# A change to a kernel

A Trainium2 kernel in raw Bass. Each change is traced through the code before it is run; then its result is given, and at the end why.

## The inputs

From the reference program:

~~~python
kernel_name = 'mk_adaln_d2_jaxref_r8_31ac50'
~~~

The reference program's inputs, by name, type and shape:

~~~text
L0_attn_q: float32 [8, 256, 128]
L0_attn_W_query: float32 [16, 128, 8]
L0_attn_W_key: float32 [16, 128, 8]
L0_attn_W_val: float32 [16, 128, 8]
L0_attn_W_out: float32 [16, 8, 128]
L0_ffn_gate_w: float32 [32, 128]
L0_ffn_expert_gate: float32 [32, 64, 128]
L0_ffn_expert_up: float32 [32, 64, 128]
L0_ffn_expert_down: float32 [32, 128, 64]
L0_ffn_shared_gate_w: float32 [64, 128]
L0_ffn_shared_up_w: float32 [64, 128]
L0_ffn_shared_down_w: float32 [128, 64]
L0_c: float32 [8, 128]
L0_wmod: float32 [128, 768]
L1_attn_Wqkv: float32 [128, 384]
L1_attn_bqkv: float32 [384]
L1_attn_Wln: float32 [128, 128]
L1_attn_bln: float32 [128]
L1_ffn_gamma_x: float32 [128]
L1_ffn_gamma_slot: float32 [128]
L1_ffn_slot_embeds: float32 [8, 64, 128]
L1_ffn_w1: float32 [128, 512]
L1_ffn_w2: float32 [512, 128]
L1_c: float32 [8, 128]
L1_wmod: float32 [128, 768]
~~~

## The kernel

This version passes the check below. Parts that the changes do not touch are left out, as marked.

~~~python
from contextlib import ExitStack
import numpy as np
import concourse.bass as bass
from concourse import mybir
F32 = mybir.dt.float32
F32R = mybir.dt.float32r
ALU = mybir.AluOpType
ACT = mybir.ActivationFunctionType
AX = mybir.AxisListType
P = 128
B, S, D = 8, 256, 128
TB = S // P
TILES = B * TB
H, DK = 16, 8
HB = 4
HG = H // HB
STACK = P // HB
M_ROW = 3 * DK
E, I = 32, 64
# ... lines 20 to 22 left out
SB = 2
N2 = SB * S
SLOTS = 512
SC = SLOTS // P
# ... lines 27 to 29 left out
ATTN_SCALE = float(1.0 / np.sqrt(DK))
L0A, L0F, L1A, L1F = range(4)
# ... lines 32 to 38 left out
def norm_vector_stats(nc, dve, s, name, x_tiles, stats, mv, n):
    k = len(x_tiles)
    for t, x in enumerate(x_tiles):
        nc.vector.bn_stats(stats[:, t, :], x).then_inc(s[name + "_stats"], 1)
    nc.vector.drain()
    for t in range(k):
        nc.vector.bn_aggr(mv[:, t, :], stats[:, t, :]).then_inc(s[name + "_mv"], 1)
# ... lines 46 to 51 left out
def norm_vector_apply(nc, dve, s, name, x_tiles, mv, rstd, h0, n):
    dve.wait_ge(s[name + "_rstd"], n + 1)
    for t, x in enumerate(x_tiles):
        nc.vector.tensor_scalar(h0[:, t, :], x, mv[:, t, 0:1], rstd[:, t:t + 1],
                                ALU.subtract, ALU.mult).then_inc(s[name + "_h0"], 1)
NORM_SEMS = ["stats", "mv", "veps", "rstd", "h0"]
def network(nc, A, out, phases=4):
    with ExitStack() as ctx:
        def sb(name, shape, dt=F32):
            return ctx.enter_context(nc.sbuf_tensor(name, shape, dt))
        def sems(prefix, names, own=ctx):
# ... lines 63 to 66 left out
        T = {}
        T["x"] = sb("x", [P, TILES, D])
        T["ident"] = sb("ident", [P, P])
        T["ones"] = sb("ones", [P, P])
        T["ones_r"] = sb("ones_r", [P, P], F32R)
        T["mod"] = sb("mod", [P, 4, 3, B])
        T["neg_half"] = sb("neg_half", [P, 8])
        T["half"] = sb("half", [P, 8])
        T["eps"] = sb("eps", [P, 8])
        T["rows"] = sb("rows", [P, 5])
        T["wq"] = sb("wq", [P, H, DK])
# ... lines 78 to 83 stand in the diff
        T["wqk_lo"] = sb("wqk_lo", [P, 2, HG, P], F32R)
        T["gate_t"] = sb("gate_t", [P, E])
        T["gu_hi"] = sb("gu_hi", [P, 2, EP, P], F32R)
        T["gu_lo"] = sb("gu_lo", [P, 2, EP, P], F32R)
        T["down"] = sb("down", [P, EP, P])
        T["sh_hi"] = sb("sh_hi", [P, 2, I], F32R)
        T["sh_lo"] = sb("sh_lo", [P, 2, I], F32R)
        T["sh_down"] = sb("sh_down", [I, P])
        T["sel"] = sb("sel", [2 * E, EP, P], F32R)
        T["wqkv"] = sb("wqkv", [P, 3 * D])
# ... lines 94 to 117 left out
def prepare(nc, ctx, T, A, sb, sems):
    with ExitStack() as own:
        def tmp(name, shape, dt=F32):
            return own.enter_context(nc.sbuf_tensor("p_" + name, shape, dt))
# ... lines 122 to 130 left out
        ct = tmp("ct", [P, 2, B])
        wmod = tmp("wmod", [P, 2, 6 * D])
        slot = tmp("slot", [P, SC, D])
        slot_sq = tmp("slot_sq", [P, SC, D])
        slot_n = tmp("slot_n", [P, SC, D])
        ss = tmp("ss", [P, SC])
# ... lines 137 to 149 stand in the diff
            @block.sync
            def _(sp):
                sp.dma_start(c[:, 0, :], A["L0_c"]).then_inc(s["small"], 16)
                sp.dma_start(c[:, 1, :], A["L1_c"]).then_inc(s["small"], 16)
                sp.dma_start(wmod[:, 0, :], A["L0_wmod"]).then_inc(s["small"], 16)
                sp.dma_start(wmod[:, 1, :], A["L1_wmod"]).then_inc(s["small"], 16)
# ... lines 156 to 161 left out
            def _(pool):
# ... lines 163 to 170 left out
                nc.gpsimd.memset(sel0[:, :, :, :], 0.0).then_inc(s["sel0"], 1)
                pool.wait_ge(s["sel0"], 1)
                nc.gpsimd.affine_select(out=sel0[:, :, :, :], in_=sel0[:, :, :, :], compare_op=ALU.not_equal, fill=1.0,
                                        base=0, pattern=[[-2, EP], [-1, 2], [0, I]], channel_multiplier=1).then_inc(s["sel0"], 1)
                pool.wait_ge(s["sel0"], 2)
                nc.gpsimd.affine_select(out=sel0[:, :, :, :], in_=sel0[:, :, :, :], compare_op=ALU.not_equal, fill=1.0,
# ... lines 177 to 182 stand in the diff
            def _(act):
                act.dma_start(T["rows"][:, :], A["rows"]).then_inc(s["wqkv"], 16)
                act.dma_start(T["wq"][:, :, :], A["L0_attn_W_query"].rearrange("h d k -> d h k")).then_inc(s["wqkv"], 16)
                act.dma_start(T["wk"][:, :, :], A["L0_attn_W_key"].rearrange("h d k -> d h k")).then_inc(s["wqkv"], 16)
                act.dma_start(T["wv"][:, :, :], A["L0_attn_W_val"].rearrange("h d k -> d h k")).then_inc(s["wqkv"], 16)
                act.dma_start(T["wo"][:, :], A["L0_attn_W_out"].rearrange("h k e -> (h k) e")).then_inc(s["wqkv"], 16)
# ... lines 189 to 202 left out
                for n, (k, r) in enumerate(rounds):
                    act.wait_ge(s["tr"], n + 1)
                    if k < 2:
                        nc.scalar.activation(T["gu_hi"][:, k, 4 * r:4 * r + 4, :], ps[n % 4][:, :], ACT.Copy).then_inc(s["hi"], 1)
                    else:
                        nc.scalar.activation(T["down"][:, 4 * r:4 * r + 4, :], ps[n % 4][:, :], ACT.Copy).then_inc(s["fr"], 1)
                act.wait_ge(s["sh_ps"], 1)
# ... lines 210 to 215 stand in the diff
                dve.wait_ge(s["wqkv"], 5 * 16)
                dve.wait_ge(s["stk0"], 2)
                for w, st in ((T["wq"], T["wqs"]), (T["wk"], T["wks"])):
                    for k in range(3):
                        nc.vector.tensor_copy(st[:, :, :, k, :], w[:, :, :].rearrange("p (g i) k -> p g i k", i=HB)).then_inc(s["stk"], 1)
                dve.wait_ge(s["stk"], 6)
                for j, st in enumerate((T["wqs"], T["wks"])):
                    nc.vector.tensor_copy(T["wqk_hi"][:, j, :, :], st.rearrange("p g i c k -> p g (i c k)")).then_inc(s["stkhi"], 1)
                dve.wait_ge(s["stkhi"], 2)
                for j, st in enumerate((T["wqs"], T["wks"])):
                    nc.vector.tensor_tensor(T["wqk_lo"][:, j, :, :], st.rearrange("p g i c k -> p g (i c k)"),
                                            T["wqk_hi"][:, j, :, :].bitcast(F32), ALU.subtract).then_inc(s["stklo"], 1)
# ... lines 228 to 231 left out
                nc.vector.tensor_copy(T["mod"][:, :, 0, :], mod_ps[:, :, 0, :]).then_inc(s["mod"], 1)
                nc.vector.tensor_scalar(T["mod"][:, :, 1, :], mod_ps[:, :, 1, :], 1.0, None, ALU.add).then_inc(s["mod"], 1)
# ... lines 234 to 240 left out
                nc.vector.scalar_tensor_tensor(T["mod"][:, :, 2, :], sgn[:, :, :], -1.0, mag[:, :, :], ALU.add, ALU.mult).then_inc(s["mod"], 1)
# ... lines 242 to 244 left out
                nc.vector.tensor_copy(T["sel"][:, :, :], sel0[:, :, :, :].rearrange("p a j i -> p a (j i)")).then_inc(s["sel"], 1)
# ... lines 246 to 253 left out
                nc.vector.tensor_tensor(T["sh_lo"][:, :, :].rearrange("p a b -> p (a b)"), ps[6][:, 0:2 * I],
                                        T["sh_hi"][:, :, :].bitcast(F32).rearrange("p a b -> p (a b)"), ALU.subtract).then_inc(s["sh_lo"], 1)
                dve.wait_ge(s["l1"], 14 * 16)
                nc.vector.tensor_tensor(slot_sq[:, :, :], slot[:, :, :], slot[:, :, :], ALU.mult).then_inc(s["ssq"], 1)
                dve.wait_ge(s["ssq"], 1)
                nc.vector.tensor_reduce(ss[:, :], slot_sq[:, :, :], AX.X, ALU.add).then_inc(s["ss"], 1)
                dve.wait_ge(s["sn"], 1)
                nc.vector.tensor_scalar(sn[:, :], sn[:, :], 1e-12, float(D) ** -0.5, ALU.max, ALU.mult).then_inc(s["snm"], 1)
# ... lines 262 to 269 left out
            def _(pe):
# ... lines 271 to 273 left out
                    last = nc.tensor.transpose(ps[4][:, l * B:(l + 1) * B], cs[:, l, :], T["ident"][0:B, 0:B])
# ... lines 275 to 292 left out
                        last = nc.tensor.transpose(ps[n % 4][:, q * P:(q + 1) * P], src, T["ident"][:, :])
                    last.then_inc(s["tr"], 1)
                pe.wait_ge(s["l1"], 14 * 16)
                nc.tensor.transpose(ps[6][:, 0:I], shg[:, :], T["ident"][0:I, 0:I])
                nc.tensor.transpose(ps[6][:, I:2 * I], shu[:, :], T["ident"][0:I, 0:I])
                nc.tensor.transpose(ps[6][0:I, 2 * I:2 * I + P], shd[:, :], T["ident"][:, :])
                nc.tensor.transpose(ps[6][:, 2 * I + P:2 * I + P + E], gw[:, :], T["ident"][0:E, 0:E]).then_inc(s["sh_ps"], 1)
                pe.wait_ge(s["slot_n"], 1)
# ... lines 301 to 306 stand in the diff
            return own.enter_context(nc.sbuf_tensor("a_" + name, shape, dt))
        stats = tmp("stats", [P, TB, 6])
        mv = tmp("mv", [P, TB, 2])
        veps = tmp("veps", [P, 8])
        rstd = tmp("rstd", [P, 8])
        h0 = tmp("h0", [P, TB, D])
        ht = tmp("ht", [P, S])
        ht_hi = tmp("ht_hi", [P, S], F32R)
# ... lines 315 to 333 stand in the diff
        ma = own.enter_context(nc.psum_tensor("a_ma", [P, 512], F32))
# ... lines 335 to 521 stand in the diff
            return own.enter_context(nc.sbuf_tensor("e_" + name, shape, dt))
        h2_hi = tmp("h2_hi", [P, B * S], F32R)
        h2_lo = tmp("h2_lo", [P, B * S], F32R)
        ct_r = tmp("ct_r", [2 * E, B * S], F32R)
        score = tmp("score", [P, TILES, E])
# ... lines 527 to 529 left out
def expert_inputs(nc, T, sems, h2_hi, h2_lo, score):
    with ExitStack() as own:
        def tmp(name, shape, dt=F32):
            return own.enter_context(nc.sbuf_tensor("i_" + name, shape, dt))
        stats = tmp("stats", [P, TB, 6])
        mv = tmp("mv", [P, TB, 2])
        veps = tmp("veps", [P, 8])
        rstd = tmp("rstd", [P, 8])
        h0 = tmp("h0", [P, TB, D])
        ht = tmp("ht", [P, S])
# ... lines 540 to 542 left out
        with nc.Block() as block:
# ... lines 544 to 548 left out
            def _(dve):
                with dve.Fori(0, B) as b:
                    xt = [T["x"][:, bass.ds(TB * b + t, 1), :].rearrange("p a d -> p (a d)") for t in range(TB)]
# ... lines 552 to 558 left out
            def _(act):
                with act.Fori(0, B) as b:
                    act.wait_ge(s["ht_ps"], b + 1)
                    act.wait_ge(s["lo"], b)
                    nc.scalar.activation(ht[:, :], hp[:, 0:S], ACT.Identity, scale=T["mod"][:, L0F, 1, bass.ds(b, 1)],
                                         bias=T["mod"][:, L0F, 0, bass.ds(b, 1)]).then_inc(s["ht"], 1)
# ... lines 565 to 575 left out
                        last = nc.tensor.transpose(hp[:, t * P:(t + 1) * P], h0[:, t, :], T["ident"][:, :])
# ... lines 577 to 583 left out
def routing(nc, T, sems, score, ct_r):
    with ExitStack() as own:
        def tmp(name, shape, dt=F32):
            return own.enter_context(nc.sbuf_tensor("r_" + name, shape, dt))
# ... lines 588 to 600 left out
        ps = [own.enter_context(nc.psum_tensor(f"r_ps{i}", [P, 512], F32)) for i in range(4)]
# ... lines 602 to 661 left out
def expert_products(nc, T, sems, h2_hi, h2_lo, ct_r):
    with ExitStack() as own:
        def tmp(name, shape, dt=F32):
            return own.enter_context(nc.sbuf_tensor("x_" + name, shape, dt))
# ... lines 666 to 669 left out
        yts = tmp("yts", [P, N2])
        diag = tmp("diag", [P, SB, P])
# ... lines 672 to 678 left out
        with nc.Block() as block:
            @block.tensor
            def _(pe):
                with pe.Fori(0, B // SB) as q:
                    f0 = NP * q
                    cols = bass.ds(N2 * q, N2)
                    def project(p):
                        m = P if p < EP else I
                        w_hi = [T["gu_hi"][:, j, p, :] if p < EP else T["sh_hi"][:, j, :] for j in range(2)]
                        w_lo = [T["gu_lo"][:, j, p, :] if p < EP else T["sh_lo"][:, j, :] for j in range(2)]
                        if p < 2:
                            pe.wait_ge(s["act"], f0)
                        for j, dst in enumerate((g_ps[p % 2], u_ps[p % 2])):
                            nc.tensor.matmul(dst[0:m, :], w_hi[j], h2_hi[:, cols], start=True, stop=False)
                            nc.tensor.matmul(dst[0:m, :], w_hi[j], h2_lo[:, cols], start=False, stop=False)
                            nc.tensor.matmul(dst[0:m, :], w_lo[j], h2_hi[:, cols], start=False, stop=True).then_inc(s[("g", "u")[j]], 1)
                        if p < EP:
                            nc.tensor.matmul(w_ps[p % 2][:, :], T["sel"][:, p, :], ct_r[:, cols], start=True, stop=True).then_inc(s["u"], 1)
# ... lines 697 to 737 left out
                        nc.vector.tensor_scalar(diag[:, k, :], T["ident"][:, :], T["mod"][:, L0F, 2, bass.ds(SB * q + k, 1)], None,
                                                ALU.mult).then_inc(s["diag"], 1)
# ... lines 740 to 758 left out
def linear_attention(nc, T, sems):
    with ExitStack() as own:
        def tmp(name, shape, dt=F32):
            return own.enter_context(nc.sbuf_tensor("l_" + name, shape, dt))
        NT = TB * SB
        stats = tmp("stats", [P, NT, 6])
        mv = tmp("mv", [P, NT, 2])
        veps = tmp("veps", [P, 8])
        rstd = tmp("rstd", [P, 8])
        h0 = tmp("h0", [P, NT, D])
        ht = tmp("ht", [P, N2])
# ... lines 770 to 791 left out
        yts = tmp("yts", [P, N2])
        diag = tmp("diag", [P, SB, P])
        ht_ps = own.enter_context(nc.psum_tensor("l_ht_ps", [P, 512], F32))
        qk_ps = own.enter_context(nc.psum_tensor("l_qk", [P, NT, 2 * D], F32))
# ... lines 796 to 810 left out
                    nc.gpsimd.tensor_tensor(nq[:, :], n2[:, :], T["half"][:, 0:NT], ALU.pow).then_inc(s["nq"], 1)
                    pool.wait_ge(s["kn"], q + 1)
                    nc.gpsimd.tensor_tensor(knr[:, :], kn[:, :], T["half"][:, 0:SB], ALU.pow).then_inc(s["knr"], 1)
# ... lines 814 to 820 left out
                        nc.vector.tensor_scalar(diag[:, k, :], T["ident"][:, :], T["mod"][:, L1A, 2, bass.ds(SB * q + k, 1)], None,
                                                ALU.mult).then_inc(s["diag"], 1)
# ... lines 823 to 895 left out
                        last = nc.tensor.transpose(ht_ps[:, t * P:(t + 1) * P], h0[:, t, :], T["ident"][:, :])
# ... lines 897 to 899 left out
                        nc.tensor.matmul(qk_ps[:, t, :], ht[:, t * P:(t + 1) * P], T["wqkv"][:, 0:2 * D], start=True, stop=False)
# ... lines 901 to 903 left out
                        nc.tensor.matmul(v_ps[:, t, :], ht[:, t * P:(t + 1) * P], T["wqkv"][:, 2 * D:3 * D], start=True, stop=False)
# ... lines 905 to 919 left out
                        last = nc.tensor.transpose(qt_ps[:, t * P:(t + 1) * P], q2n[:, t, :], T["ident"][:, :])
# ... lines 921 to 925 left out
                        nc.tensor.matmul(z, T["wqkv"][:, 2 * D:3 * D], ht[:, k * S:(k + 1) * S], start=True, stop=False)
# ... lines 927 to 938 left out
        def tmp(name, shape, dt=F32):
            return own.enter_context(nc.sbuf_tensor("s_" + name, shape, dt))
        stats = tmp("stats", [P, TB, 6])
        mv = tmp("mv", [P, TB, 2])
        veps = tmp("veps", [P, 8])
        rstd = tmp("rstd", [P, 8])
        h0 = tmp("h0", [P, TB, D])
        ht = tmp("ht", [P, S])
# ... lines 947 to 987 left out
                    nc.gpsimd.tensor_tensor(norm[:, :], ssum[:, :], T["half"][:, 0:TB], ALU.pow).then_inc(s["norm"], 1)
            @block.vector
            def _(dve):
                nc.vector.tensor_scalar(gdiag[:, :], T["ident"][:, :], T["gx"][:, 0:1], float(D) ** 0.5,
                                        ALU.mult, ALU.mult).then_inc(s["gdiag"], 1)
# ... lines 993 to 996 left out
                    nc.vector.tensor_scalar(bdiag[:, :], T["ident"][:, :], T["mod"][:, L1F, 2, bass.ds(b, 1)], None,
                                            ALU.mult).then_inc(s["bdiag"], 1)
# ... lines 999 to 1001 left out
                    nc.vector.tensor_scalar(norm[:, :], norm[:, :], 1e-12, None, ALU.max).then_inc(s["nm"], 1)
# ... lines 1003 to 1015 left out
                        nc.vector.tensor_scalar(d_slot[:, k, :], T["ident"][:, :], m_slot[:, k:k + 1], -1.0,
                                                ALU.mult, ALU.mult).then_inc(s["d"], 1)
                    for t in range(TB):
                        nc.vector.tensor_scalar(d_tok[:, t, :], T["ident"][:, :], m_tok[:, t:t + 1], -1.0,
                                                ALU.mult, ALU.mult).then_inc(s["d"], 1)
# ... lines 1021 to 1065 left out
                        last = nc.tensor.transpose(pd[:, t * P:(t + 1) * P], h0[:, t, :], T["ident"][:, :])
# ... lines 1067 to 1150 left out
~~~

## The check

Each version is built for the chip and then run in the instruction-level simulator with its race detector on. The run must end, and the outputs must be finite and agree with the reference within bounds. A version can fail by a data race, a semaphore race, a deadlock, NaN or inf, wrong values, a read of memory that it has not written, or a refusal by the build. The simulator fills memory that was never written with NaN and refuses most reads of bytes that still belong to an earlier tile.

## Change 1, to the kernel above

~~~diff
--- before.py
+++ after.py
@@ -78,6 +78,8 @@
         T["wk"] = sb("wk", [P, H, DK])
         T["wv"] = sb("wv", [P, H, DK])
         T["wo"] = sb("wo", [P, D])
+        T["diag"] = sb("diag", [P, 4, B, P])
+        T["wo_b"] = sb("wo_b", [P, B, D])
         T["wqs"] = sb("wqs", [P, HG, HB, 4, DK])
         T["wks"] = sb("wks", [P, HG, HB, 4, DK])
         T["wqk_hi"] = sb("wqk_hi", [P, 2, HG, P], F32R)
@@ -137,13 +139,14 @@
         sn = tmp("sn", [P, SC])
         sr = tmp("sr", [P, SC])
         sgn = tmp("sgn", [P, 4, B])
+        wot = tmp("wot", [P, P])
         raw = tmp("raw", [P, 4, B])
         mag = tmp("mag", [P, 4, B])
         sel0 = tmp("sel0", [2 * E, EP, 2, I])
         ps = [own.enter_context(nc.psum_tensor(f"p_ps{i}", [P, 512], F32)) for i in range(8)]
         s = sems("p", ["x", "small", "wqkv", "gate", "up", "downw", "l1", "const", "id0", "cs", "ct_ps", "ct",
                        "mod_ps", "mod", "sgn", "raw", "gates", "stk0", "stk", "stkhi", "stklo", "tr", "hi", "lo", "fr",
-                       "ssq", "ss", "sn", "snm", "sr", "slot_n", "sel0", "selm", "sel", "gt", "sh_hi", "sh_lo", "sh_ps"], own)
+                       "ssq", "ss", "sn", "snm", "sr", "slot_n", "sel0", "selm", "sel", "gt", "sh_hi", "sh_lo", "sh_ps", "diag", "wot_ps", "wot", "wob_ps", "wob"], own)
         x = T["x"]
         rounds = [(k, r) for k in range(3) for r in range(EP // 4)]
         with nc.Block() as block:
@@ -177,6 +180,10 @@
                                         base=-E, pattern=[[-2, EP], [-1, 2], [0, I]], channel_multiplier=1).then_inc(s["selm"], 1)
                 nc.gpsimd.memset(T["wqs"][:, :, :, :, :], 0.0).then_inc(s["stk0"], 1)
                 nc.gpsimd.memset(T["wks"][:, :, :, :, :], 0.0).then_inc(s["stk0"], 1)
+                pool.wait_ge(s["mod"], 3)
+                for site in range(4):
+                    nc.gpsimd.tensor_tensor(T["diag"][:, site, :, :], T["ident"][:, :].unsqueeze(1).to_broadcast([P, B, P]),
+                                            T["mod"][:, site, 2, :].unsqueeze(2).to_broadcast([P, B, P]), ALU.mult).then_inc(s["diag"], 1)
                 pool.wait_ge(s["ss"], 1)
                 nc.gpsimd.tensor_tensor(sn[:, :], ss[:, :], T["half"][:, 0:SC], ALU.pow).then_inc(s["sn"], 1)
             @block.scalar
@@ -210,6 +217,11 @@
                 nc.scalar.activation(T["sh_hi"][:, :, :], ps[6][:, 0:2 * I], ACT.Copy).then_inc(s["sh_hi"], 1)
                 nc.scalar.activation(T["sh_down"][:, :], ps[6][0:I, 2 * I:2 * I + P], ACT.Copy).then_inc(s["gt"], 1)
                 nc.scalar.activation(T["gate_t"][:, :], ps[6][:, 2 * I + P:2 * I + P + E], ACT.Copy).then_inc(s["gt"], 1)
+                act.wait_ge(s["wot_ps"], 1)
+                nc.scalar.activation(wot[:, :], ps[0][:, 0:P], ACT.Copy).then_inc(s["wot"], 1)
+                for k in range(2):
+                    act.wait_ge(s["wob_ps"], k + 1)
+                    nc.scalar.activation(T["wo_b"][:, 4 * k:4 * k + 4, :], ps[1 + k][:, :], ACT.Copy).then_inc(s["wob"], 1)
                 act.wait_ge(s["l1"], 14 * 16)
             @block.vector
             def _(dve):
@@ -301,6 +313,17 @@
                 for k in range(SC):
                     last = nc.tensor.transpose(ps[7][:, k * P:(k + 1) * P], slot_n[:, k, :], T["ident"][:, :])
                 last.then_inc(s["sh_ps"], 1)
+                pe.wait_ge(s["wqkv"], 5 * 16)
+                pe.wait_ge(s["fr"], 4)
+                nc.tensor.transpose(ps[0][:, 0:P], T["wo"][:, :], T["ident"][:, :]).then_inc(s["wot_ps"], 1)
+                pe.wait_ge(s["wot"], 1)
+                pe.wait_ge(s["diag"], 1)
+                for k in range(2):
+                    nc.tensor.matmul(ps[1 + k][:, :], wot[:, :], T["diag"][:, L0A, 4 * k:4 * k + 4, :].rearrange("p b n -> p (b n)"),
+                                     start=True, stop=True).then_inc(s["wob_ps"], 1)
+def need(eng, sem, n):
+    if not isinstance(n, int) or n > 0:
+        eng.wait_ge(sem, n)
 def attention(nc, T, sems):
     with ExitStack() as own:
         def tmp(name, shape, dt=F32):
@@ -315,19 +338,17 @@
         ht_lo = tmp("ht_lo", [P, S], F32R)
         hs = tmp("hs", [P, 2, 2, S])
         qs = tmp("qs", [P, HG, S], F32R)
-        ks = tmp("ks", [P, HG, S], F32R)
-        qblk = tmp("qblk", [P, HG, HB, S], F32R)
-        vaug = tmp("vaug", [P, TB, H, STACK])
-        mx = tmp("mx", [P, TB, HB, HG])
-        nm = tmp("nm", [P, TB, HB, HG, 2])
-        mt = tmp("mt", [2 * H, S], F32R)
+        ks = [tmp(f"ks{i}", [P, HG, S], F32R) for i in range(2)]
+        qblk = [tmp(f"qblk{i}", [P, HG, HB, S], F32R) for i in range(2)]
+        vaug = [tmp(f"vaug{i}", [P, TB, H, STACK]) for i in range(2)]
+        mx = tmp("mx", [P, TB, HG, HB])
+        nm = tmp("nm", [P, TB, HG, HB, 2])
+        mt = [tmp(f"mt{i}", [2 * HB, 2, S]) for i in range(2)]
         pt = tmp("pt", [P, 2, TB, HB, S])
         us = tmp("us", [P, HG, S])
         rec = tmp("rec", [P, TB, H])
         o = tmp("o", [P, TB, H, DK])
         ots = tmp("ots", [P, S])
-        yts = tmp("yts", [P, S])
-        diag = tmp("diag", [P, P])
         ring = [own.enter_context(nc.psum_tensor(f"a_ring{i}", [P, 2, S], F32)) for i in range(2)]
         st = [own.enter_context(nc.psum_tensor(f"a_st{i}", [P, 2, S], F32)) for i in range(2)]
         u = own.enter_context(nc.psum_tensor("a_u", [P, HG, S], F32))
@@ -335,187 +356,309 @@
         mb = own.enter_context(nc.psum_tensor("a_mb", [P, 512], F32))
         s = sems("a", ["n_" + n for n in NORM_SEMS] +
                  ["ht_ps", "ht", "ht_hi", "ht_lo", "v_ps", "v", "qk_ps", "qk_hs", "qs", "ks", "ring_free", "qblk",
-                  "s_ps", "mx", "nm_hi", "nm", "mt_ps", "mt", "mblk", "st_ps", "pt", "pv", "us", "ut_ps", "rec", "o",
-                  "ot_ps", "ots", "yt_ps", "yts", "diag", "xo", "x1", "zero", "vinit"], own)
+                  "s_ps", "nm_hi", "nm", "mt_ps", "mt", "mblk", "st_ps", "pt", "pv", "us", "ut_ps", "rec", "o",
+                  "ot_ps", "ots", "xo", "x1", "zero", "vinit"], own)
         FILLS = 4 + 16
-        STEPS = [(g, qt, ip) for g in range(HG) for qt in range(TB) for ip in range(2)]
+        STEPS = [(g, t, ip) for g in range(HG) for t in range(TB) for ip in range(2)]
+        def windows(eng, window):
+            for b in (0, 1):
+                window(b, b % 2)
+            with eng.Fori(0, (B - 4) // 2) as turn:
+                window(2 * turn + 2, 0, True)
+                window(2 * turn + 3, 1, True)
+            for b in range(B - 2, B + 2):
+                window(b, b % 2)
+        def parts(b, inner):
+            if inner:
+                return True, True, True, True
+            return b < B, 1 <= b <= B, 2 <= b, b + 1 < B
         with nc.Block() as block:
             @block.gpsimd
             def _(pool):
-                nc.gpsimd.memset(qblk[:, :, :, :].bitcast(F32), 0.0).then_inc(s["zero"], 1)
-                nc.gpsimd.memset(vaug[:, :, :, :], 0.0).then_inc(s["vinit"], 1)
-                pool.wait_ge(s["vinit"], 1)
-                nc.gpsimd.memset(vaug[:, :, :, DK:DK + 1], 1.0).then_inc(s["zero"], 1)
+                for i in range(2):
+                    nc.gpsimd.memset(qblk[i][:, :, :, :].bitcast(F32), 0.0).then_inc(s["zero"], 1)
+                    nc.gpsimd.memset(vaug[i][:, :, :, :], 0.0).then_inc(s["vinit"], 1)
+                    pool.wait_ge(s["vinit"], i + 1)
+                    nc.gpsimd.memset(vaug[i][:, :, :, DK:DK + 1], 1.0).then_inc(s["zero"], 1)
                 with pool.Fori(0, B) as b:
                     norm_pool_rstd(nc, pool, s, "n", mv, veps, rstd, T["eps"], T["neg_half"], b)
+                    pool.wait_ge(s["ht_hi"], b + 1)
+                    nc.gpsimd.tensor_tensor(ht_lo[:, :], ht[:, :], ht_hi[:, :].bitcast(F32), ALU.subtract).then_inc(s["ht_lo"], 1)
             @block.sync
             def _(sp):
-                sp.wait_ge(s["zero"], 2)
-                with sp.Fori(0, B) as b:
-                    sp.wait_ge(s["qs"], 2 * b + 2)
+                def maxima(b, half, par):
+                    sp.wait_ge(s["mt"], 2 * b + half + 1)
                     for i in range(HB):
-                        r = slice(i * STACK, (i + 1) * STACK)
-                        sp.dma_start(qblk[r, :, i, :].bitcast(F32), qs[r, :, :].bitcast(F32)).then_inc(s["qblk"], 16)
-                sp.wait_ge(s["mblk"], 16 * HG * HB * B)
+                        r = i * STACK + M_ROW
+                        sp.dma_start(qblk[par][r:r + 2, 2 * half:2 * half + 2, i, :].bitcast(F32),
+                                     mt[half][2 * i:2 * i + 2, :, :]).then_inc(s["mblk"], 16)
+                def window(b, par, inner=False):
+                    front, back, tail, nxt = parts(b, inner)
+                    if back:
+                        maxima(b - 1, 1, 1 - par)
+                    if front:
+                        sp.wait_ge(s["qs"], 2 * b + 2)
+                        for i in range(HB):
+                            r = slice(i * STACK, (i + 1) * STACK)
+                            sp.dma_start(qblk[par][r, :, i, :].bitcast(F32), qs[r, :, :].bitcast(F32)).then_inc(s["qblk"], 16)
+                        maxima(b, 0, par)
+                sp.wait_ge(s["zero"], 4)
+                windows(sp, window)
             @block.vector
             def _(dve):
-                dve.sem_inc(s["ring_free"], 1)
-                with dve.Fori(0, B) as b:
-                    xt = [T["x"][:, bass.ds(TB * b + t, 1), :].rearrange("p a d -> p (a d)") for t in range(TB)]
-                    norm_vector_stats(nc, dve, s, "n", xt, stats, mv, b)
-                    norm_vector_apply(nc, dve, s, "n", xt, mv, rstd, h0, b)
-                    nc.vector.tensor_scalar(diag[:, :], T["ident"][:, :], T["mod"][:, L0A, 2, bass.ds(b, 1)], None,
-                                            ALU.mult).then_inc(s["diag"], 1)
-                    dve.wait_ge(s["ht_hi"], b + 1)
-                    nc.vector.tensor_tensor(ht_lo[:, :], ht[:, :], ht_hi[:, :].bitcast(F32), ALU.subtract).then_inc(s["ht_lo"], 1)
+                def tiles(b):
+                    if isinstance(b, int):
+                        return [T["x"][:, TB * b + t, :] for t in range(TB)]
+                    return [T["x"][:, bass.ds(TB * b + t, 1), :].rearrange("p a d -> p (a d)") for t in range(TB)]
+                def stack(b, k, par):
+                    dve.wait_ge(s["qk_hs"], 4 * b + k + 1)
+                    j, dst, name = (0, qs, "qs") if k < 2 else (1, ks[par], "ks")
+                    g = 2 * (k % 2)
+                    if k == 0:
+                        need(dve, s["qblk"], 16 * HB * b)
+                    nc.vector.scalar_tensor_tensor(dst[:, g:g + 2, :].rearrange("p a n -> p (a n)"),
+                                                   ring[k % 2][:, :, :].rearrange("p a n -> p (a n)"), T["rows"][:, 2 * j:2 * j + 1],
+                                                   hs[:, k % 2, :, :].rearrange("p a n -> p (a n)"), ALU.mult, ALU.add).then_inc(s[name], 1)
+                def output(b, t):
+                    dve.wait_ge(s["ut_ps"], TB * b + t + 1)
+                    ut = mb[:, :].rearrange("p (h k) -> p h k", k=STACK)
+                    nc.vector.reciprocal(rec[:, t, :], ut[:, :, DK]).then_inc(s["rec"], 1)
+                    dve.wait_ge(s["rec"], TB * b + t + 1)
+                    nc.vector.tensor_tensor(o[:, t, :, :], ut[:, :, 0:DK], rec[:, t, :].unsqueeze(2).to_broadcast([P, H, DK]),
+                                            ALU.mult).then_inc(s["o"], 1)
+                def negate(b, half):
+                    dve.wait_ge(s["ring_free"], FILLS * b + 12 + 8 * half)
+                    need(dve, s["mt_ps"], 2 * b + half - 1)
+                    g = slice(2 * half, 2 * half + 2)
+                    m, hi, lo = (a.rearrange("p t g i -> p t (g i)") for a in
+                                 (mx[:, :, g, :], nm[:, :, g, :, 0], nm[:, :, g, :, 1]))
+                    nc.vector.tensor_scalar(hi.bitcast(F32R), m, -1.0, None, ALU.mult).then_inc(s["nm_hi"], 1)
+                    dve.wait_ge(s["nm_hi"], 2 * b + half + 1)
+                    nc.vector.scalar_tensor_tensor(lo.bitcast(F32R), m, -1.0, hi, ALU.mult, ALU.subtract).then_inc(s["nm"], 1)
+                def window(b, par, inner=False):
+                    front, back, tail, nxt = parts(b, inner)
+                    if isinstance(b, int) and b == 0:
+                        norm_vector_stats(nc, dve, s, "n", tiles(0), stats, mv, 0)
+                        norm_vector_apply(nc, dve, s, "n", tiles(0), mv, rstd, h0, 0)
+                        values(0, 0)
+                    for k in range(4):
+                        if front:
+                            stack(b, k, par)
+                            dve.wait_ge(s[("qs", "qs", "ks", "ks")[k]], 2 * b + k % 2 + 1)
+                            dve.sem_inc(s["ring_free"], 1)
+                        if tail and k == 3:
+                            output(b - 2, 0)
+                    if nxt:
+                        norm_vector_stats(nc, dve, s, "n", tiles(b + 1), stats, mv, b + 1)
+                    if tail:
+                        output(b - 2, 1)
+                    for k, (g, t, ip) in enumerate(STEPS):
+                        if front:
+                            dve.wait_ge(s["s_ps"], 16 * b + k + 1)
+                            nc.vector.tensor_reduce(mx[:, t, g, 2 * ip:2 * ip + 2], ring[k % 2][:, :, :], AX.X, ALU.max).then_inc(s["ring_free"], 1)
+                            if k == 7:
+                                negate(b, 0)
+                            if k == 15:
+                                negate(b, 1)
+                        if tail and k == 1:
+                            dve.wait_ge(s["xo"], b - 1)
+                            x2 = T["x"][:, TB * (b - 2):TB * (b - 1), :] if isinstance(b, int) else T["x"][:, bass.ds(TB * b - 2 * TB, TB), :]
+                            x2 = x2.rearrange("p a d -> p (a d)")
+                            nc.vector.tensor_tensor(x2, x2, mb[:, 0:S], ALU.add).then_inc(s["x1"], 1)
+                        if nxt and k == 3:
+                            norm_vector_apply(nc, dve, s, "n", tiles(b + 1), mv, rstd, h0, b + 1)
+                        if nxt and k == 13:
+                            values(b + 1, 1 - par)
+                def values(b, par):
                     dve.wait_ge(s["v_ps"], b + 1)
                     for t in range(TB):
-                        nc.vector.tensor_copy(vaug[:, t, :, 0:DK], ma[:, S + t * P:S + (t + 1) * P].rearrange("p (h k) -> p h k", k=DK)).then_inc(s["v"], 1)
-                    for k in range(4):
-                        dve.wait_ge(s["qk_hs"], 4 * b + k + 1)
-                        j, dst, name = (0, qs, "qs") if k < 2 else (1, ks, "ks")
-                        g = 2 * (k % 2)
-                        nc.vector.scalar_tensor_tensor(dst[:, g:g + 2, :].rearrange("p a n -> p (a n)"),
-                                                       ring[k % 2][:, :, :].rearrange("p a n -> p (a n)"), T["rows"][:, 2 * j:2 * j + 1],
-                                                       hs[:, k % 2, :, :].rearrange("p a n -> p (a n)"), ALU.mult, ALU.add).then_inc(s[name], 1)
-                        dve.wait_ge(s[name], 2 * b + k % 2 + 1)
-                        dve.sem_inc(s["ring_free"], 1)
-                    for k, (g, qt, ip) in enumerate(STEPS):
-                        dve.wait_ge(s["s_ps"], 16 * b + k + 1)
-                        nc.vector.tensor_reduce(mx[:, qt, 2 * ip:2 * ip + 2, g], ring[k % 2][:, :, :], AX.X, ALU.max).then_inc(s["ring_free"], 1)
-                    dve.wait_ge(s["ring_free"], FILLS * (b + 1) + 1)
-                    nc.vector.tensor_scalar(nm[:, :, :, :, 0].bitcast(F32R).rearrange("p t i g -> p t (i g)"),
-                                            mx[:, :, :, :].rearrange("p t i g -> p t (i g)"), -1.0, None, ALU.mult).then_inc(s["nm_hi"], 1)
-                    dve.wait_ge(s["nm_hi"], b + 1)
-                    nc.vector.scalar_tensor_tensor(nm[:, :, :, :, 1].bitcast(F32R).rearrange("p t i g -> p t (i g)"),
-                                                   mx[:, :, :, :].rearrange("p t i g -> p t (i g)"), -1.0,
-                                                   nm[:, :, :, :, 0].rearrange("p t i g -> p t (i g)"),
-                                                   ALU.mult, ALU.subtract).then_inc(s["nm"], 1)
-                    for t in range(TB):
-                        dve.wait_ge(s["ut_ps"], TB * b + t + 1)
-                        ut = (ma, mb)[t][:, :].rearrange("p (h k) -> p h k", k=STACK)
-                        nc.vector.reciprocal(rec[:, t, :], ut[:, :, DK]).then_inc(s["rec"], 1)
-                        dve.wait_ge(s["rec"], TB * b + t + 1)
-                        nc.vector.tensor_tensor(o[:, t, :, :], ut[:, :, 0:DK], rec[:, t, :].unsqueeze(2).to_broadcast([P, H, DK]),
-                                                ALU.mult).then_inc(s["o"], 1)
-                    dve.wait_ge(s["xo"], b + 1)
-                    x2 = T["x"][:, bass.ds(TB * b, TB), :].rearrange("p a d -> p (a d)")
-                    nc.vector.tensor_tensor(x2, x2, mb[:, S:2 * S], ALU.add).then_inc(s["x1"], 1)
+                        nc.vector.tensor_copy(vaug[par][:, t, :, 0:DK], ma[:, S + t * P:S + (t + 1) * P].rearrange("p (h k) -> p h k", k=DK)).then_inc(s["v"], 1)
+                windows(dve, window)
             @block.scalar
             def _(act):
-                with act.Fori(0, B) as b:
+                def modulated(b):
+                    at = (lambda c: T["mod"][:, L0A, c, b:b + 1]) if isinstance(b, int) else (lambda c: T["mod"][:, L0A, c, bass.ds(b, 1)])
                     act.wait_ge(s["ht_ps"], b + 1)
-                    nc.scalar.activation(ht[:, :], ma[:, 0:S], ACT.Identity, scale=T["mod"][:, L0A, 1, bass.ds(b, 1)],
-                                         bias=T["mod"][:, L0A, 0, bass.ds(b, 1)]).then_inc(s["ht"], 1)
+                    need(act, s["qk_ps"], 4 * b)
+                    nc.scalar.activation(ht[:, :], ma[:, 0:S], ACT.Identity, scale=at(1), bias=at(0)).then_inc(s["ht"], 1)
                     act.wait_ge(s["ht"], b + 1)
                     nc.scalar.activation(ht_hi[:, :], ht[:, :], ACT.Copy).then_inc(s["ht_hi"], 1)
-                    for k in range(4):
-                        act.wait_ge(s["qk_ps"], 4 * b + k + 1)
-                        j = k // 2
-                        bias = T["rows"][:, 4:5] if j else 0.0
-                        nc.scalar.activation(hs[:, k % 2, :, :].bitcast(F32R), ring[k % 2][:, :, :], ACT.Identity, bias=bias,
-                                             scale=T["rows"][:, 2 * j + 1:2 * j + 2]).then_inc(s["qk_hs"], 1)
-                    act.wait_ge(s["mt_ps"], b + 1)
-                    nc.scalar.activation(mt[:, :], mb[0:2 * H, 0:S], ACT.Copy).then_inc(s["mt"], 1)
-                    act.wait_ge(s["mt"], b + 1)
-                    for i in range(HB):
-                        r = i * STACK + M_ROW
-                        for g in range(HG):
-                            act.dma_start(qblk[r:r + 2, g, i, :].bitcast(F32),
-                                          mt[i * 2 * HG + 2 * g:i * 2 * HG + 2 * g + 2, :].bitcast(F32)).then_inc(s["mblk"], 16)
-                    for k, (g, nt, ip) in enumerate(STEPS):
-                        act.wait_ge(s["st_ps"], 16 * b + k + 1)
-                        if nt == 0 and ip == 0:
-                            if g >= 2:
-                                act.wait_ge(s["pv"], HG * b + g - 1)
-                            else:
-                                act.wait_ge(s["pv"], HG * b)
-                        nc.scalar.activation(pt[:, g % 2, nt, 2 * ip:2 * ip + 2, :], st[k % 2][:, :, :], ACT.Exp,
-                                             scale=ATTN_SCALE).then_inc(s["pt"], 1)
-                    act.wait_ge(s["pv"], HG * (b + 1))
-                    for g in (0, 2):
-                        nc.scalar.activation(us[:, g:g + 2, :], u[:, g:g + 2, :], ACT.Copy).then_inc(s["us"], 1)
-                    act.wait_ge(s["ot_ps"], b + 1)
-                    nc.scalar.activation(ots[:, :], ma[:, 0:S], ACT.Copy).then_inc(s["ots"], 1)
-                    act.wait_ge(s["yt_ps"], b + 1)
-                    nc.scalar.activation(yts[:, :], mb[:, 0:S], ACT.Copy).then_inc(s["yts"], 1)
+                def rounded(b, k):
+                    act.wait_ge(s["qk_ps"], 4 * b + k + 1)
+                    j = k // 2
+                    bias = T["rows"][:, 4:5] if j else 0.0
+                    nc.scalar.activation(hs[:, k % 2, :, :].bitcast(F32R), ring[k % 2][:, :, :], ACT.Identity, bias=bias,
+                                         scale=T["rows"][:, 2 * j + 1:2 * j + 2]).then_inc(s["qk_hs"], 1)
+                def maxima(b, half):
+                    act.wait_ge(s["mt_ps"], 2 * b + half + 1)
+                    need(act, s["mblk"], 16 * HB * (2 * b + half - 1))
+                    nc.scalar.activation(mt[half][:, :, :].bitcast(F32R), ma[0:2 * HB, :].rearrange("p (g n) -> p g n", g=2), ACT.Copy).then_inc(s["mt"], 1)
+                def exponentials(b, k):
+                    g, nt, ip = STEPS[k]
+                    act.wait_ge(s["st_ps"], 16 * b + k + 1)
+                    if k % 4 == 0:
+                        need(act, s["pv"], HG * b + g - 1)
+                    nc.scalar.activation(pt[:, g % 2, nt, 2 * ip:2 * ip + 2, :], st[k % 2][:, :, :], ACT.Exp,
+                                         scale=ATTN_SCALE).then_inc(s["pt"], 1)
+                def products(b, half):
+                    act.wait_ge(s["pv"], HG * b + 2 * half + 2)
+                    if half == 0:
+                        need(act, s["ut_ps"], TB * b)
+                    nc.scalar.activation(us[:, 2 * half:2 * half + 2, :], u[:, 2 * half:2 * half + 2, :], ACT.Copy).then_inc(s["us"], 1)
+                def window(b, par, inner=False):
+                    front, back, tail, nxt = parts(b, inner)
+                    if isinstance(b, int) and b == 0:
+                        modulated(0)
+                    if front:
+                        rounded(b, 0)
+                    if back:
+                        maxima(b - 1, 1)
+                    if tail:
+                        products(b - 2, 1)
+                    for k in range(16):
+                        if front and 1 <= k <= 3:
+                            rounded(b, k)
+                        if back:
+                            exponentials(b - 1, k)
+                        if tail and k == 8:
+                            act.wait_ge(s["ot_ps"], b - 1)
+                            need(act, s["xo"], b - 2)
+                            nc.scalar.activation(ots[:, :], mb[:, 0:S], ACT.Copy).then_inc(s["ots"], 1)
+                        if front and k == 12:
+                            maxima(b, 0)
+                        if back and k == 13:
+                            products(b - 1, 0)
+                        if nxt and k == 13:
+                            modulated(b + 1)
+                windows(act, window)
             @block.tensor
             def _(pe):
-                pe.wait_ge(s["zero"], 2)
-                with pe.Fori(0, B) as b:
+                def transposed(b):
                     pe.wait_ge(s["n_h0"], TB * (b + 1))
-                    pe.wait_ge(s["x1"], b)
+                    need(pe, s["mt"], 2 * b - 1)
                     for t in range(TB):
                         last = nc.tensor.transpose(ma[:, t * P:(t + 1) * P], h0[:, t, :], T["ident"][:, :])
                     last.then_inc(s["ht_ps"], 1)
+                def values(b):
                     pe.wait_ge(s["ht"], b + 1)
                     for t in range(TB):
                         last = nc.tensor.matmul(ma[:, S + t * P:S + (t + 1) * P], ht[:, t * P:(t + 1) * P],
                                                 T["wv"][:, :, :].rearrange("p h k -> p (h k)"), start=True, stop=True)
                     last.then_inc(s["v_ps"], 1)
-                    pe.wait_ge(s["ht_lo"], b + 1)
-                    for k in range(4):
-                        pe.wait_ge(s["ring_free"], FILLS * b + k)
-                        j = k // 2
-                        for a in range(2):
-                            g = 2 * (k % 2) + a
-                            dst = ring[k % 2][:, a, :]
-                            nc.tensor.matmul(dst, T["wqk_hi"][:, j, g, :], ht_hi[:, :], start=True, stop=False)
-                            nc.tensor.matmul(dst, T["wqk_hi"][:, j, g, :], ht_lo[:, :], start=False, stop=False)
-                            last = nc.tensor.matmul(dst, T["wqk_lo"][:, j, g, :], ht_hi[:, :], start=False, stop=True)
-                        last.then_inc(s["qk_ps"], 1)
-                    pe.wait_ge(s["ks"], 2 * b + 2)
-                    pe.wait_ge(s["qblk"], 16 * HB * (b + 1))
-                    for k, (g, qt, ip) in enumerate(STEPS):
-                        pe.wait_ge(s["ring_free"], FILLS * b + 4 + k)
-                        for a in range(2):
-                            last = nc.tensor.matmul(ring[k % 2][:, a, :], qblk[:, g, 2 * ip + a, qt * P:(qt + 1) * P],
-                                                    ks[:, g, :], start=True, stop=True)
-                        last.then_inc(s["s_ps"], 1)
-                    pe.wait_ge(s["nm"], b + 1)
-                    for t in range(TB):
-                        last = nc.tensor.transpose(mb[0:2 * H, t * P:(t + 1) * P],
-                                                   nm[:, t, :, :, :].rearrange("p i g l -> p (i g l)"), T["ident"][:, :])
+                def project(b, k):
+                    if k == 0:
+                        pe.wait_ge(s["ht_lo"], b + 1)
+                    need(pe, s["ring_free"], FILLS * b + k - 1)
+                    j = k // 2
+                    for a in range(2):
+                        g = 2 * (k % 2) + a
+                        dst = ring[k % 2][:, a, :]
+                        nc.tensor.matmul(dst, T["wqk_hi"][:, j, g, :], ht_hi[:, :], start=True, stop=False)
+                        nc.tensor.matmul(dst, T["wqk_hi"][:, j, g, :], ht_lo[:, :], start=False, stop=False)
+                        last = nc.tensor.matmul(dst, T["wqk_lo"][:, j, g, :], ht_hi[:, :], start=False, stop=True)
+                    last.then_inc(s["qk_ps"], 1)
+                def scores(b, k, par):
+                    g, qt, ip = STEPS[k]
+                    if k == 0:
+                        pe.wait_ge(s["ks"], 2 * b + 2)
+                        pe.wait_ge(s["qblk"], 16 * HB * (b + 1))
+                    pe.wait_ge(s["ring_free"], FILLS * b + 3 + k)
+                    for a in range(2):
+                        last = nc.tensor.matmul(ring[k % 2][:, a, :], qblk[par][:, g, 2 * ip + a, qt * P:(qt + 1) * P],
+                                                ks[par][:, g, :], start=True, stop=True)
+                    last.then_inc(s["s_ps"], 1)
+                def maxima(b, half, nxt):
+                    pe.wait_ge(s["nm"], 2 * b + half + 1)
+                    if half == 0:
+                        need(pe, s["mt"], 2 * b)
+                    elif nxt:
+                        pe.wait_ge(s["v"], TB * (b + 2))
+                    for g in range(2):
+                        for t in range(TB):
+                            last = nc.tensor.transpose(ma[0:2 * HB, g * S + t * P:g * S + (t + 1) * P],
+                                                       nm[:, t, 2 * half + g, :, :].rearrange("p i l -> p (i l)"), T["ident"][:, :])
                     last.then_inc(s["mt_ps"], 1)
-                    pe.wait_ge(s["mblk"], 16 * HB * HG * (b + 1))
-                    pe.wait_ge(s["v"], TB * (b + 1))
-                    pe.wait_ge(s["us"], 2 * b)
-                    def values(g):
-                        pe.wait_ge(s["pt"], 16 * b + 4 * (g + 1))
-                        for nt in range(TB):
-                            for i in range(HB):
-                                last = nc.tensor.matmul(u[i * STACK:(i + 1) * STACK, g, :], vaug[:, nt, HB * g + i, :],
-                                                        pt[:, g % 2, nt, i, :], start=(nt == 0), stop=(nt == TB - 1),
-                                                        skip_group_check=True)
-                        last.then_inc(s["pv"], 1)
-                    for k, (g, nt, ip) in enumerate(STEPS):
-                        if k >= 2:
-                            pe.wait_ge(s["pt"], 16 * b + k - 1)
-                        else:
-                            pe.wait_ge(s["pt"], 16 * b)
-                        nc.tensor.matmul(st[k % 2][:, :, :].rearrange("p a n -> p (a n)"), ks[:, g, nt * P:(nt + 1) * P],
-                                         qblk[:, g, 2 * ip:2 * ip + 2, :].rearrange("p a n -> p (a n)"),
-                                         start=True, stop=True).then_inc(s["st_ps"], 1)
-                        if nt == 0 and ip == 1 and g >= 1:
-                            values(g - 1)
-                    values(HG - 1)
-                    for t in range(TB):
+                def shifted(b, k, par):
+                    g, nt, ip = STEPS[k]
+                    if k % 8 == 0:
+                        pe.wait_ge(s["mblk"], 16 * HB * (2 * b + k // 8 + 1))
+                    need(pe, s["pt"], 16 * b + k - 1)
+                    nc.tensor.matmul(st[k % 2][:, :, :].rearrange("p a n -> p (a n)"), ks[par][:, g, nt * P:(nt + 1) * P],
+                                     qblk[par][:, g, 2 * ip:2 * ip + 2, :].rearrange("p a n -> p (a n)"),
+                                     start=True, stop=True).then_inc(s["st_ps"], 1)
+                def products(b, g, par):
+                    pe.wait_ge(s["pt"], 16 * b + 4 * (g + 1))
+                    if g == 0:
+                        need(pe, s["us"], 2 * b)
+                    for nt in range(TB):
+                        for i in range(HB):
+                            last = nc.tensor.matmul(u[i * STACK:(i + 1) * STACK, g, :], vaug[par][:, nt, HB * g + i, :],
+                                                    pt[:, g % 2, nt, i, :], start=(nt == 0), stop=(nt == TB - 1),
+                                                    skip_group_check=True)
+                    last.then_inc(s["pv"], 1)
+                def heads(b, t):
+                    if t == 0:
                         pe.wait_ge(s["us"], 2 * (b + 1))
-                        for g in range(HG):
-                            last = nc.tensor.transpose((ma, mb)[t][:, g * P:(g + 1) * P], us[:, g, t * P:(t + 1) * P], T["ident"][:, :])
-                        last.then_inc(s["ut_ps"], 1)
+                        need(pe, s["x1"], b)
+                    else:
+                        pe.wait_ge(s["o"], TB * b + t)
+                    for g in range(HG):
+                        last = nc.tensor.transpose(mb[:, g * P:(g + 1) * P], us[:, g, t * P:(t + 1) * P], T["ident"][:, :])
+                    last.then_inc(s["ut_ps"], 1)
+                def outputs_transposed(b):
                     pe.wait_ge(s["o"], TB * (b + 1))
                     for t in range(TB):
-                        last = nc.tensor.transpose(ma[:, t * P:(t + 1) * P], o[:, t, :, :].rearrange("p h k -> p (h k)"), T["ident"][:, :])
+                        last = nc.tensor.transpose(mb[:, t * P:(t + 1) * P], o[:, t, :, :].rearrange("p h k -> p (h k)"), T["ident"][:, :])
                     last.then_inc(s["ot_ps"], 1)
+                def project_out(b):
                     pe.wait_ge(s["ots"], b + 1)
-                    nc.tensor.matmul(mb[:, 0:S], T["wo"][:, :], ots[:, :], start=True, stop=True).then_inc(s["yt_ps"], 1)
-                    pe.wait_ge(s["yts"], b + 1)
-                    pe.wait_ge(s["diag"], b + 1)
-                    for t in range(TB):
-                        last = nc.tensor.matmul(mb[:, S + t * P:S + (t + 1) * P], yts[:, t * P:(t + 1) * P], diag[:, :],
-                                                start=True, stop=True)
+                    w = T["wo_b"][:, b, :] if isinstance(b, int) else T["wo_b"][:, bass.ds(b, 1), :].rearrange("p a e -> p (a e)")
+                    for t in range(TB):
+                        last = nc.tensor.matmul(mb[:, t * P:(t + 1) * P], ots[:, t * P:(t + 1) * P], w, start=True, stop=True)
                     last.then_inc(s["xo"], 1)
+                def window(b, par, inner=False):
+                    front, back, tail, nxt = parts(b, inner)
+                    if isinstance(b, int) and b == 0:
+                        transposed(0)
+                        values(0)
+                    if front:
+                        project(b, 0)
+                    if tail:
+                        products(b - 2, HG - 1, par)
+                    if back:
+                        maxima(b - 1, 1, front)
+                    for k in range(8):
+                        if front and 1 <= k <= 3:
+                            project(b, k)
+                        if back:
+                            shifted(b - 1, k, 1 - par)
+                        if tail and k == 3:
+                            heads(b - 2, 0)
+                        if back and k == 5:
+                            products(b - 1, 0, 1 - par)
+                        if tail and k == 5:
+                            heads(b - 2, 1)
+                        if tail and k == 7:
+                            outputs_transposed(b - 2)
+                    for k in range(16):
+                        if front:
+                            scores(b, k, par)
+                        if tail and k == 1:
+                            project_out(b - 2)
+                        if back and k % 2 == 1:
+                            shifted(b - 1, 8 + k // 2, 1 - par)
+                        if back and k == 3:
+                            products(b - 1, 1, 1 - par)
+                        if front and k == 9:
+                            maxima(b, 0, nxt)
+                        if back and k == 11:
+                            products(b - 1, 2, 1 - par)
+                        if nxt and k == 11:
+                            transposed(b + 1)
+                        if nxt and k == 13:
+                            values(b + 1)
+                pe.wait_ge(s["zero"], 4)
+                windows(pe, window)
 def experts(nc, T, sems):
     with ExitStack() as own:
         def tmp(name, shape, dt=F32):
~~~

### Trace

1. The diff, hunk by hunk.
   - Setup adds SBUF `diag` [P,4,B,P] and `wo_b` [P,B,D].
   - `prepare` adds `wot` and semaphores diag, wot_ps, wot, wob_ps, wob.
   - Pool adds four `tensor_tensor` into `T["diag"]` after `mod` >= 3.
   - ACT adds the `wot` copy from ps[0] and `wo_b` copies from ps[1], ps[2].
   - PE adds a transpose of `wo` into ps[0] and two matmuls; `need` is defined.
   - `attention` doubles ks, qblk, vaug, mt; reshapes mx, nm; drops yts, diag; and rewrites all queues as windows b = 0..B+1, with a rolled middle of (B-4)//2 = 2 turns covering b = 2..5, then 6..9.

2. Space. `diag` is 4·8·128·4 = 16384 bytes and `wo_b` 4096 per partition. In attention ks adds 4096, qblk 16384, vaug 2·16·32·4 = 4096. For mt, the old [32,256] took 1 KiB and the new pair of [8,2,256] takes 4 KiB. Removed yts and diag give back 1.5 KiB. Growth in the attention phase is near 47 KiB. Printed persistent tensors: x 8192, gu_hi and gu_lo 32 units each if EP = 16 (16384 each), down 8192, sel 8192, wqk pairs 4096 each: 64 KiB, plus 11 KiB or so of small ones and the new 20 KiB. Attention: qblk 32 KiB, pt 16 KiB, ks 8, vaug 8, hs 4, qs 4, us 4, rest about 11. That is near 90 KiB. The total stays below 208 KiB on the printed lines. `prepare` holds wmod 6144 and slots 6 KiB beside left-out tensors; its sum cannot be formed.

3. Pool `diag` in `prepare`. `pool.wait_ge(s["mod"], 3)` needs the DVE's third `mod` increment, which follows the gates. Does it close a cycle? Pool had already issued the memsets of wqs/wks and the sel work that DVE awaits before this line. `sgn` and `raw` run before `mod` 3. DVE's `sn` wait comes later, and Pool reaches `sn` after diag. No cycle shows. `ident` is written on Pool earlier or under `id0`; the wait on `mod` 3 is behind PE transposes using ident.

4. PE: `pe.wait_ge(s["diag"], 1)`. Only site L0A = 0 is read, and the first Pool increment is site 0. Does the count 1 identify site 0? Pool is strict FIFO and all four increments come from one engine, so the first is site 0. The matmul reads `T["diag"][:, 0, 4k:4k+4, :]`, 512 columns, into one bank. wot = woᵀ, so lhsT.T = wo, and wo @ diag scales each output column by the gate: correct. Operands are F32 both. Who else uses T["diag"]? No other printed reader; the other phases keep local diag.

5. ps[0], ps[1], ps[2] reuse. The transposes of `rounds` use ps[n%4] for n = 0..11 when EP = 16. Rounds 0..7 are gu (k<2), rounds 8..11 down, evacuated under `fr` by ACT. `pe.wait_ge(s["fr"], 4)` covers n = 8..11, so ps[0..2] are free of ACT reads. DVE reads for `lo` of rounds 0..7 precede: PE must have waited before reusing those banks in rounds 8..11 (left-out lines). Other increments of `fr` do not appear in printed lines. ACT: `wot` waits `wot_ps` 1; PE then waits `wot` 1. `wo_b` copies wait on `wob_ps` k+1. ACT has no earlier item blocked on this: the slot tail needs `slot_n` on another engine, and the sh_ps 2 copy is DVE or ACT in left-out lines. If ACT's `sr`-type steps stood after, PE's `slot_n` wait precedes its new lines; the printed ACT end is only `act.wait_ge(s["l1"], 14 * 16)`. ACT produces nothing after, so no cycle appears. `wob` itself is never awaited; Block end joins the engines.

6. Ring fills in attention. Removed `dve.sem_inc(s["ring_free"], 1)` at the start shifts all by one. Project k waits 20b + k - 1: fill k reuses the bank of fill k-2, whose release makes the count 20b + k - 1. Scores wait 20b + 3 + k: the fill index is 4+k, less 1. Consistent. `negate(b,0)` at k=7 waits 20b + 12 = 4 + 8; half 1 waits 20b + 20. Both right. Are ring_free increments mixed between DVE sequencer `sem_inc` and engine reduces? All from DVE; the stack waits for qs/ks before sem_inc. A sem_inc at k = 0 of window b+1 could overtake the last reduce of b, but negate(b,1) waited for 20(b+1).

7. `qs` reuse. `stack` k=0 waits `qblk` 16·4·b, so copies of b-1 finished. For k=2,3 ks[par] is written: the last reader of ks[par] is shifted(b-2, ·) in window b-1, ended at score k=15. Is it ordered? stack(b,2) waits qk_hs 4b+3, which follows qk_ps, which PE issues in window b after shifted(b-2,15). PE completes in order, and that chain passes. qblk[par] overwritten by SP after qs 2b+2 (project(b,1) done), behind shifted(b-2,15) likewise. The M_ROW rows: does the qs copy overwrite rows 24,25 of each stack? It writes all 32 rows, including zeros from weights, then `maxima(b,0)` writes rows 24..25 after mt, which follows scores, which follow qblk full. Scores g≥2 run while half 0 is rewritten: maxima(b,0) touches groups 0,1, and all scores of g 0,1 (k 0..7) precede negate half 0. Half 1 touches groups 2,3 after all reductions. ks rows 24,25 hold 1 through the bias row. On the DRAM side none.

8. mblk counter: two DMA sets in flight. SP issues maxima(b-1,1) in window b, then qblk, then maxima(b,0). `shifted(b,0)` waits 16·4·(2b+1): is half 1 possibly incrementing early? maxima(b,1) waits mt 2b+2; ACT's maxima(b,1) waits `need(mblk, 64·2b... )` = 16·HB·(2b+1-1) = 64·2b, which covers only through half 1 of b-1. So half-1 DMAs could be in flight with half 0 of b: eight DMAs share one semaphore. Could `mblk` >= 64(2b+1) be met by half 1's increments while half 0 has not landed? On values: half-0 DMAs post after ma copy at window b k=12; half 1 needs nm 2b+2 and PE maxima(b,1) in window b+1, then ACT mt. No wait in that chain is on mblk half 0. PE's maxima(b,1) precedes shifted(b,0). So four half-0 DMAs and four half-1 DMAs may be in flight together, and the wait for 64(2b+1) can be met by a mix. The DMA page of the Trainium skill warns that two DMAs in flight sharing one semaphore make such a wait unsound. Does anything order it? SP's `maxima(b,1)` waits only mt. Between them SP has no mblk wait.

9. Could other waits close that? PE maxima(b,1) waits nm and v; ACT maxima(b,1) `need` = 64·2b, met once half 1 of b-1 landed. project(b+1,0) precedes it, on ring_free 20(b+1)-1. None of these involves mblk half 0. The SP queue order does not order completions, as the skill says completion is not FIFO per issuing engine. So `pe.wait_ge(s["mblk"], 16 * HB * (2 * b + k // 8 + 1))` at k = 0 is reachable by different increments; in b = 0 the target 64 can come from half 0 or half 1.

10. The qblk semaphore for comparison: four DMAs per b, next b waits for all through `stack`'s need. It closes.

11. Other places. `ma` halves: transposed(b+1) at k=11 waits mt 2(b+1)-1 = 2b+1, half 0 copied; values write the upper half; maxima(b,1) waits v for b+1 and, via ht, the lower half read. `mb`: heads(t=1) waits o; outputs wait o; project_out waits ots; x1 closes. `us` half 0 written at ACT k=13 for b-1 needs ut_ps 2(b-1), closed. For `u`, products(b,0) waits us 2b. pt waits pv 4b+g-1. `need(ht_lo)` overwrite: DVE→Pool ht_lo(b+1) writes after ht_hi, which waits qk_ps 4b+4 through ht; closed. `mx` reuse in window b+1: negate of b read it on DVE earlier, and nm_hi is awaited, with the last `nm` op in order by PE's `maxima(b, 1)`, which waits for `nm` before the scores of b+1 that the reduces wait for. bf operands: `mt` written as F32R, DMA'd as F32: legal.

12. Weighing. The waits form no cycle seen, and the values agree. The sharing of `mblk` by halves 0 and 1 is the one fault, present on any schedule as an unordered increment against a wait, although in time half 0 lands long before. The detector judges ordering, so a semaphore race is the forecast, with passing left open should half 0 be ordered by an unprinted rule.

Verdict before the run: it fails with a semaphore race (chance of passing: 34 in 100).

### Result

The version failed with a semaphore race.

~~~text
SemaphoreRace: SP (I-378) increments semaphore 122:a_mblk from 64 to 80 and is not ordered after PE (I-1816)'s wait for it >= 64, which can be met by SP (I-373) (incremented it to 16), SP (I-374) (incremented it to 32), SP (I-375) (incremented it to 48), SP (I-376) (incremented it to 64) and also by SP (I-374) (incremented it to 32), SP (I-375) (incremented it to 48), SP (I-376) (incremented it to 64) and this update: on hardware the wait may pass after either.
~~~

## Trying a fix

Step 8 found it. SP I-373 to I-376 are batch 0's half 0, and I-378 belongs to half 1. SP must wait for every earlier `mblk` count before each half. Separately, `values` refills `vaug` before group 3 of two batches back is read.

~~~diff
--- before.py
+++ after.py
@@ -389,4 +389,5 @@
                 def maxima(b, half, par):
                     sp.wait_ge(s["mt"], 2 * b + half + 1)
+                    need(sp, s["mblk"], 16 * HB * (2 * b + half))
                     for i in range(HB):
                         r = i * STACK + M_ROW
@@ -441,5 +442,6 @@
                         norm_vector_stats(nc, dve, s, "n", tiles(0), stats, mv, 0)
                         norm_vector_apply(nc, dve, s, "n", tiles(0), mv, rstd, h0, 0)
-                        values(0, 0)
+                    if front:
+                        values(b, par)
                     for k in range(4):
                         if front:
@@ -468,7 +470,6 @@
                         if nxt and k == 3:
                             norm_vector_apply(nc, dve, s, "n", tiles(b + 1), mv, rstd, h0, b + 1)
-                        if nxt and k == 13:
-                            values(b + 1, 1 - par)
                 def values(b, par):
+                    need(dve, s["pv"], HG * (b - 1))
                     dve.wait_ge(s["v_ps"], b + 1)
                     for t in range(TB):
~~~

Each half's increments now follow all those counted before. The `vaug` copy moves to the start of its own window and waits for `pv` 4(b - 1). PE issues that product before `maxima(b - 1, 1)` waits for `v`, and `project(b, 0)` needs only ring releases of the previous window, so no cycle appears. No space is added. Another fault in the rewritten windows or an unseen line remains the main risk. Chance of passing: 77 in 100.

The patched version deadlocked.

~~~text
DeadlockException: Deadlock detected!
simulate(): machine quiescent with 6 timeline(s) still parked — deadlock:
  Core 0: PE waits for ACT, ACT waits for PE.
  The program has branches, so an instruction said to be still to come may never run.
  Core 0: PE is stuck at I-4619 (FusedRegOps, just before kernel.py:618): a_ots (Sem131) is 0 and must be >= 1. ACT I-1357 (Activation, kernel.py:527) would add 1, but comes 3 instructions after I-1352, where ACT is stuck; 5 more instructions would add to it.
  Core 0: ACT is stuck at I-1352 (RegisterAlu, just before kernel.py:502): a_st_ps (Sem123) is 24 and must be >= 25. PE I-2045 (Matmult, kernel.py:587) adds 1 on each pass of its loop, and PE is stuck in that loop at I-4619; 79 more instructions would add to it.
[cut]
~~~

### A second try, on top of the first

The first try's cause stands: the run passed the point of the `mblk` race, and a deadlock that it hid now shows. It is in window b = 2, the first with a tail. PE is in `project_out(0)`, waiting for `ots` >= 1. ACT waits for `st_ps` >= 25, which is 16 * 1 + 8 + 1, in `exponentials(1, 8)`; its `ots` copy comes after that call at k == 8. `shifted(1, 8)` would give count 25, but PE issues it after `project_out(0)`. Change 1 wrote both orders, and neither line was touched by the first try. The `ots` copy must precede the eighth-step wait. At k == 7 it follows `exponentials(1, 7)`, whose `st_ps` count 24 is already there, and PE issues `outputs_transposed` right after `shifted(1, 7)`, so `ot_ps` can arrive.

~~~diff
--- before.py
+++ after.py
@@ -522,5 +522,5 @@
                         if back:
                             exponentials(b - 1, k)
-                        if tail and k == 8:
+                        if tail and k == 7:
                             act.wait_ge(s["ot_ps"], b - 1)
                             need(act, s["xo"], b - 2)
~~~

With the copy at k == 7, `ots` needs only `heads` and `outputs_transposed` from PE's first loop and `output` on DVE, which wait for exponentials up to step 3 and for `rounded(b, 3)`. Both come earlier on ACT. The later waits on `pv`, `mt_ps`, `ht_ps` and `xo` were recounted and close no cycle. What remains is a race the deadlock hid, in windows that had not run yet. Chance of passing: 77 in 100.

The patched version passed the check.

The check passes, so the race and the deadlock are cured. `vaug` and half 0's wait had no run of their own; no chip run was made. "must wait for every earlier" is too strong: at half 0 PE's order already does it, and ACT's `need` without `- 1` would also serve. SP gives up overlap of the halves. `project(b, 0)` also waits for `ht_lo`. "up to step 3": `shifted(b - 1, 7)` waits for step 5.

## Why change 1 failed

An increment that a wait did not count is safe when ordered after the wait or after the counted increments; half 1 was neither. The first kernel shared `mblk` too, but waited for all 16 DMAs of a batch. Two in-order queues deadlock when each waits ahead of the line that releases the other. On a chip PE could read stale maxima rows, by the skill's DMA page; the harm is not run.

The trace in hindsight. The forecast was right, for the reported cause. Steps 8 and 9 decided it: no `mblk` wait that covers half 0 lies between the halves.

Step 12 is false in "the one fault", in "the values agree" and in "The waits form no cycle seen". The run of the first try confirms the cycle; change 1 wrote both of its orders.

The `vaug` fault is read from the code, and no run reported it. In window 1, DVE's `values(b + 1, 1 - par)` writes batch 2 into `vaug[0]` at k = 13, while PE reads batch 0 there in window 2 through `products(b - 2, HG - 1, par)`. Step 11 passed over `vaug`. In the patched version `values(b, par)` runs in window b behind `need(dve, s["pv"], HG * (b - 1))`.

Step 1, "rewrites all queues as windows", is false for Pool, which keeps `with pool.Fori(0, B) as b:`. Step 2, "near 47 KiB", recounts to 45.5. Step 5 leaned on left-out lines for the banks, and step 7's "ks rows 24,25 hold 1" was a guess. The passing run reports no fault at either place, but it does not show the left-out lines.

To carry over. When one DMA stage is split into halves that can be in flight together, check whether a wait on their shared semaphore can be met by the other half. When a buffer is doubled in such a pipeline, check that its last reader in a later window comes before the next write. When two queues are rewritten with interleaved steps, walk both orders through the first window in which every stage is present.
